# A change to a kernel

A Trainium2 kernel in raw Bass. Each change is traced through the code before it is run; then its result is given, and at the end why.

## The inputs

The reference program's inputs, by name, type and shape:

~~~text
x: float32 [128, 128, 128]
adj: float32 [128, 128]
L0_gnn_edge_bias: float32 [128, 128]
L0_gnn_gate_weight: float32 [128, 1]
L0_gnn_bias_gate: float32 [128, 1]
L0_gnn_out_edge_bias: float32 [128, 128]
L0_gnn_out_gate_weight: float32 [128, 1]
L0_gnn_out_bias_gate: float32 [128, 1]
L0_gnn_loop_gate: float32 [128, 1]
L1_gnn_Wg0: float32 [128, 128]
L1_gnn_bg0: float32 [128]
L1_gnn_Wg1: float32 [128, 128]
L1_gnn_bg1: float32 [128]
L1_gnn_Wih: float32 [4, 512, 128]
L1_gnn_Whh: float32 [4, 512, 128]
L1_gnn_bih: float32 [4, 512]
L1_gnn_bhh: float32 [4, 512]
L2_gnn_W1: float32 [256, 128]
L2_gnn_b1: float32 [256]
L2_gnn_g1: float32 [256]
L2_gnn_be1: float32 [256]
L2_gnn_W2: float32 [128, 256]
L2_gnn_b2: float32 [128]
L2_gnn_g2: float32 [128]
L2_gnn_be2: float32 [128]
L3_gnn_W: float32 [128, 384]
~~~

## The kernel

This version passes the check below. Parts that the changes do not touch are left out, as marked.

~~~python
from contextlib import ExitStack
import concourse.bass as bass
from concourse import mybir
F32 = mybir.dt.float32
ALU = mybir.AluOpType
ACT = mybir.ActivationFunctionType
AX = mybir.AxisListType.X
B, N, D = 128, 128, 128
GB = 4
S = 2
NIT = B // (GB * S)
NG = B // GB
C = GB * N
H1 = 2
NH, HD = 4, 32
EPS = 1e-5
MASKED = -3.0e38
MAXW = 4
GI, GF, GG, GO = range(4)
class Steps:
    def __init__(self, *names):
        self.at = {n: k + 1 for k, n in enumerate(names)}
        self.total = len(names)
    def done(self, it, name):
        return it * self.total + (self.total + self.at[name])
    def done_before(self, it, name):
        return it * self.total + self.at[name]
UNITS = [(1, 0, N, 0, GB // 2), (1, 0, N, GB // 2, GB // 2)]
UNITS += [(p, j, N // p, 0, GB) for p in range(2, MAXW + 1) for j in range(p)]
NU = len(UNITS)
PRE_PE = Steps("gates", "in", "out", "x1t", "xw0", "ax0", "xw1", "ax1")
PRE_DVE = Steps("gates", "in", "acc_in", "out", "acc_out", "y", "stats", "aggr", "x1", "xw0", "xw1")
PRE_ACT = Steps("gates", "loop", "x1t", "h1", "h2")
PRE_POOL = Steps("veps", "rstd")
CELL_PE = Steps(*[f"{u}{x}" for u in range(NU) for x in ("ig", "fo")])
CELL_ACT = Steps(*[f"{u}{x}" for u in range(NU) for x in (("i", "g", "o", "t") if UNITS[u][1] == 0 else ("i", "g", "f", "o", "t"))])
CELL_DVE = Steps(*[f"{u}{x}" for u in range(NU) for x in (("c", "h") if UNITS[u][1] == 0 else ("ig", "fc", "c", "h"))])
POST_PE = Steps("hT", "agg", "w1a", "w1b")
POST_DVE = Steps("y", "stats", "aggr", "x2", "bna", "bnb")
POST_ACT = Steps("agg")
POST_POOL = Steps("veps", "rstd")
KEEP = Steps("keep")
MLP_PE = Steps("w1a", "w1b", "w2")
MLP_ACT = Steps("h0", "h1", "out")
MLP_DVE = Steps("bn")
FILL = {
# ... lines 47 to 57 left out
SHIFT = {"pre": 1, "keep": 0, "post": -1}
IN_PE, IN_ACT = Steps("zt"), Steps("z", "x3")
IN_DVE, IN_POOL = Steps("y", "stats", "aggr"), Steps("veps", "rstd", "mr", "shift")
QKV_PE, QKV_ACT = Steps("x3t", "q", "k", "v"), Steps("x3t", "q", "k", "v")
ATT_PE = Steps("sc0", "sc1", "sc2", "sc3", "pt0", "pt1", "pv0", "pt2", "pv1", "pt3", "pv2", "pv3")
ATT_ACT = Steps("exp0", "exp1", "pt0", "exp2", "pt1", "exp3", "pt2", "pt3")
ATT_DVE = Steps("m0", "max0", "m1", "max1", "m2", "max2", "m3", "max3")
ATT_POOL = Steps("sub0", "sub1", "sub2", "sub3")
SAVE_ACT = Steps("x3k")
OUT_DVE, OUT_POOL, OUT_ACT = Steps("rec", "att", "stats", "aggr"), Steps("y", "veps", "rstd", "mr", "shift"), Steps("out")
def exists(it):
    return not isinstance(it, int) or 0 <= it < NIT
def over(eng, body, ahead=1):
    for it in range(-ahead, 1):
        body(it)
    with eng.Fori(1, NIT - ahead) as it:
        body(it)
    for it in range(NIT - ahead, NIT + 1):
        body(it)
def build(nc, t, out):
    x2_dram = nc.dram_tensor("x2_dram", (N, B, D), F32, kind="Internal").ap()
    with ExitStack() as top:
        def sb(name, shape, ctx=top):
            return ctx.enter_context(nc.sbuf_tensor(name, shape, F32))
        def sem(name, ctx=top):
            return ctx.enter_context(nc.semaphore(name))
        def flat(ap):
            return ap.rearrange("p a b -> p (a b)")
        bank = [top.enter_context(nc.psum_tensor(f"bank{k}", [128, 512], F32)) for k in range(8)]
# ... lines 87 to 92 left out
        w3 = sb("w3", [128, 3 * D])
        mask = sb("mask", [128, 128])
# ... lines 95 to 100 left out
        def settle(eng):
            eng.sem_inc(carrier, 1)
        with ExitStack() as one:
# ... lines 104 to 146 left out
                    def _(sp):
                        for dst, src in loads:
                            sp.dma_start(dst[:], src).then_inc(consts_in, 16)
                        sp.dma_start(gate_b[:, 0:2], t["gate_b"]).then_inc(consts_in, 16)
                        sp.wait_ge(consts_in, 16 * (len(loads) + 1))
                    @block.gpsimd
                    def _(pool):
                        pool.memset(ident[:], 0.0).then_inc(pool_set, 1)
                        pool.memset(minus_half[:], -0.5).then_inc(pool_set, 1)
                        pool.wait_ge(pool_set, 2)
                        pool.affine_select(out=ident[:], in_=ident[:], compare_op=ALU.not_equal, fill=1.0, base=0,
                                           pattern=[[-1, 128]], channel_multiplier=1).then_inc(pool_set, 1)
                        pool.memset(gate_b[:, 2:3], 0.0).then_inc(pool_set, 1)
                        pool.wait_ge(dve_set, 11)
                        pool.tensor_tensor(deg[:, 4:5], deg[:, 3:4], minus_half[:, 0:1], ALU.pow).then_inc(pool_set, 1)
                    @block.vector
                    def _(dve):
                        done = [0]
                        def step(ins):
                            done[0] += 1
                            ins.then_inc(dve_set, 1)
                            dve.wait_ge(dve_set, done[0])
                        dve.wait_ge(consts_in, 16 * (len(loads) + 1))
                        dve.wait_ge(pool_set, 3)
                        step(nc.vector.tensor_scalar(tmp[:], adjT[:], 0.0, None, ALU.is_gt))
                        step(nc.vector.scalar_tensor_tensor(tmp2[:], adjT[:], 0.0, tmp[:], ALU.min, ALU.add))
                        step(nc.vector.tensor_tensor(w_inT[:], tmp2[:], adjT[:], ALU.mult))
                        step(nc.vector.tensor_scalar(tmp[:], adj[:], 0.0, None, ALU.is_gt))
                        step(nc.vector.scalar_tensor_tensor(origin[:], adj[:], 0.0, tmp[:], ALU.min, ALU.add))
                        step(nc.vector.tensor_tensor(w_outT[:], origin[:], adjT[:], ALU.mult))
                        step(nc.vector.tensor_tensor(an[:], adj[:], ident[:], ALU.add))
                        step(nc.vector.reduce_sum(deg[:, 0:1], an[:], AX))
                        step(nc.vector.tensor_tensor(tmp[:], adjT[:], ident[:], ALU.add))
                        step(nc.vector.tensor_tensor(tmp2[:], ident[:], an[:], ALU.mult))
                        nc.vector.reduce_sum(deg[:, 1:2], tmp[:], AX)
                        nc.vector.reduce_sum(deg[:, 2:3], tmp2[:], AX).then_inc(dve_link, 1)
                        dve.wait_ge(dve_link, 1)
                        nc.vector.tensor_tensor(deg[:, 5:6], deg[:, 1:2], deg[:, 2:3], ALU.subtract).then_inc(dve_link, 1)
                        dve.wait_ge(dve_link, 2)
                        step(nc.vector.tensor_tensor(deg[:, 3:4], deg[:, 0:1], deg[:, 5:6], ALU.add))
                        step(nc.vector.tensor_scalar(mask[:], adj[:], 0.0, MASKED, ALU.is_equal, ALU.mult))
                        step(nc.vector.tensor_tensor(b_cell[:], bih[:], bhh[:], ALU.add))
                        dve.wait_ge(pool_set, 5)
                        step(nc.vector.tensor_scalar(tmp[:], ident[:], deg[:, 4:5], None, ALU.mult))
                        dve.wait_ge(pe_set, 1)
                        step(nc.vector.tensor_scalar(a_hatT[:], bank[0][:, 0:128], deg[:, 4:5], None, ALU.mult))
                    @block.tensor
                    def _(pe):
                        pe.wait_ge(dve_set, 14)
                        pe.matmul(bank[0][:, 0:128], an[:], tmp[:], start=True, stop=True).then_inc(pe_set, 1)
# ... lines 197 to 203 left out
            PB = [bank[0], bank[1]]
            QB = [bank[2], bank[3]]
            PT, QT = [tile[0], tile[1]], [tile[2], tile[3]]
            GATE = [[bank[4], bank[5]], [bank[6], bank[7]]]
# ... lines 208 to 225 left out
                def _(sp):
                    for s in range(S):
                        sp.sem_inc(x2_out[s], 16)
                        sp.sem_inc(agg_out[s], 16)
                    def body(it):
                        if exists(it - 1):
                            for s in range(S):
                                sp.wait_ge(post_dve[s], POST_DVE.done(it - 1, "x2"))
                                settle(sp)
                                sp.dma_start(x2_dram[:, group(it - 1, s), :], x2[s][:]).then_inc(x2_out[s], 16)
                                sp.wait_ge(post_act[s], POST_ACT.done(it - 1, "agg"))
                                settle(sp)
                                sp.dma_start(agg_all[:, group(it - 1, s), :], agg[s][:]).then_inc(agg_out[s], 16)
                        if exists(it + 2):
                            for s in range(S):
                                sp.wait_ge(pre_dve[s], PRE_DVE.done_before(it + 2, "y"))
                                settle(sp)
                                sp.wait_ge(pre_pe[s], PRE_PE.done_before(it + 2, "gates"))
                                settle(sp)
                                sp.dma_start(x_t[s][:], t["x_t"][:, group(it + 2, s), :]).then_inc(x_in[s], 16)
                                sp.dma_start(x_f[s][:], t["x_f"][:, group(it + 2, s), :]).then_inc(x_in[s], 16)
                    for it in (-2, -1, 0):
                        body(it)
                    with sp.Fori(1, NIT - 2) as it:
                        body(it)
                    for it in (NIT - 2, NIT - 1, NIT):
                        body(it)
                    for s in range(S):
                        sp.wait_ge(agg_out[s], 16 * NIT + 16)
                        sp.wait_ge(x2_out[s], 16 * NIT + 16)
# ... lines 256 to 346 left out
                    def piece(stage, it, s, name):
                        if stage != "keep":
                            (pre if stage == "pre" else post)(it, s, name)
# ... lines 350 to 510 left out
                    def piece(stage, it, s, name):
                        if stage != "keep":
                            (pre if stage == "pre" else post)(it, s, name)
                    over(dve, body_of(cell, piece))
                @block.gpsimd
                def _(pool):
                    for s in range(S):
                        pool.sem_inc(pre_pool[s], PRE_POOL.total)
                        pool.sem_inc(keep_pool[s], KEEP.total)
                        pool.sem_inc(post_pool[s], POST_POOL.total)
                    def rstd(r, mv, done, steps, it):
                        settle(pool)
                        pool.tensor_scalar(r[:], mv[:, :, 1], EPS, None, ALU.add).then_inc(done, 1)
                        pool.wait_ge(done, steps.done(it, "veps"))
                        pool.tensor_tensor(r[:], r[:], minus_half[:], ALU.pow).then_inc(done, 1)
                    def piece(stage, it, s, name):
                        if stage == "pre" and name == "stats":
                            pool.wait_ge(pre_dve[s], PRE_DVE.done(it, "aggr"))
                            rstd(ln_r[s], ln_mv[s], pre_pool[s], PRE_POOL, it)
                        elif name == "stats":
                            pool.wait_ge(post_dve[s], POST_DVE.done(it, "aggr"))
                            rstd(post_r[s], post_mv[s], post_pool[s], POST_POOL, it)
                        elif name == "keep":
                            pool.wait_ge(post_dve[s], POST_DVE.done_before(it, "y"))
                            settle(pool)
                            pool.wait_ge(pre_dve[s], PRE_DVE.done(it, "x1"))
                            settle(pool)
                            pool.tensor_copy(x1k[s][:], x1[s][:]).then_inc(keep_pool[s], 1)
                    over(pool, body_of(lambda it, s, u, inside: inside(), piece))
# ... lines 540 to 562 left out
        def bn_pool(pool, s_dve, s_pool, n, var, scale):
            pool.wait_ge(s_dve, n)
            pool.tensor_scalar(scale, var, EPS, None, ALU.add).then_inc(s_pool, 1)
            pool.wait_ge(s_pool, 1)
            pool.tensor_tensor(scale, scale, minus_half[:, 0:n], ALU.pow).then_inc(s_pool, 1)
# ... lines 568 to 578 left out
                def _(pool):
                    bn_pool(pool, bn1_dve, bn1_pool, H1, bn1_mv[:, :, 1], bn1_scale[:])
                @block.tensor
                def _(pe):
                    for s in range(S):
                        pe.sem_inc(mlp_pe[s], MLP_PE.total)
                    with pe.Fori(0, NIT) as it:
                        for s in range(S):
                            for h in range(H1):
                                pe.wait_ge(mlp_act[s], MLP_ACT.done_before(it, f"h{h}"))
                                settle(pe)
                                pe.matmul(W1B[s][h][:], w1T[:, h * 128:(h + 1) * 128], cols(it, s), start=True,
                                          stop=True).then_inc(mlp_pe[s], 1)
                        for s in range(S):
                            pe.wait_ge(mlp_act[s], MLP_ACT.done_before(it, "out"))
                            pe.wait_ge(mlp_dve[s], MLP_DVE.done_before(it, "bn"))
                            for h in range(H1):
                                pe.wait_ge(mlp_act[s], MLP_ACT.done(it, f"h{h}"))
                                last = pe.matmul(W2B[s][:], w2T[:, h, :], hid1[s][:, h, :], start=(h == 0),
                                                 stop=(h == H1 - 1))
                            last.then_inc(mlp_pe[s], 1)
                @block.scalar
                def _(act):
                    for s in range(S):
                        act.sem_inc(mlp_act[s], MLP_ACT.total)
                    act.wait_ge(bn1_dve, BN1_DONE)
                    with act.Fori(0, NIT) as it:
                        for s in range(S):
                            for h, name in enumerate(("w1a", "w1b")):
                                act.wait_ge(mlp_pe[s], MLP_PE.done(it, name))
                                act.activation(hid1[s][:, h, :], W1B[s][h][:], ACT.Relu, bias=bn1_shift[:, h:h + 1],
                                               scale=bn1_scale[:, h:h + 1]).then_inc(mlp_act[s], 1)
                        for s in range(S):
                            act.wait_ge(mlp_dve[s], MLP_DVE.done(it, "bn"))
                            settle(act)
                            act.activation(cols(it, s), W2B[s][:].rearrange("p (b n) -> p b n", b=GB),
                                           ACT.Copy).then_inc(mlp_act[s], 1)
                @block.vector
                def _(dve):
                    for s in range(S):
                        dve.sem_inc(mlp_dve[s], MLP_DVE.total)
                    n = bn_dve(dve, bn1_dve, bn1_pool, H1, [bn1_stats[:, h, :, :].rearrange("p a b -> p (a b)") for h in range(H1)],
                               [bn1_mv[:, h, :] for h in range(H1)], bn1_par[:, 0, :], bn1_par[:, 1, :], bn1_par[:, 2, :],
                               bn1_scale[:], bn1_shift[:])
                    assert n == BN1_DONE
                    with dve.Fori(0, NIT) as it:
                        for s in range(S):
                            dve.wait_ge(mlp_pe[s], MLP_PE.done(it, "w2"))
                            settle(dve)
                            dve.bn_stats(bn2_stats[:, bass.ds(it * S + s, 1), :].rearrange("p a b -> p (a b)"),
                                         W2B[s][:]).then_inc(mlp_dve[s], 1)
        with ExitStack() as three:
            def sb3(name, shape):
                return sb(name, shape, three)
            bn2_dve, bn2_pool = sem("bn2_dve", three), sem("bn2_pool", three)
            ones_set = sem("ones_set", three)
            x2_in, out_done = ([sem(f"{n}{s}", three) for s in range(S)] for n in ("x2_in", "out_done"))
            in_pe, in_act, in_dve, in_pool, qkv_pe, qkv_act, att_pe, att_act, att_dve, att_pool, save_act, out_dve, out_pool, out_act = (
                [sem(f"{n}{s}", three) for s in range(S)]
                for n in ("in_pe", "in_act", "in_dve", "in_pool", "qkv_pe", "qkv_act", "att_pe", "att_act", "att_dve",
                          "att_pool", "save_act", "out_dve", "out_pool", "out_act"))
            x2b = [sb3(f"x2b{s}", [128, GB, D]) for s in range(S)]
            z, ya, yc, x3, x3k, x3T, qT, kT, fin = ([sb3(f"{n}{s}", [128, GB, D]) for s in range(S)]
                                                    for n in ("z", "ya", "yc", "x3_", "x3k", "x3T", "qT", "kT", "fin"))
            v = [sb3(f"v{s}", [128, GB, NH, HD + 1]) for s in range(S)]
            pr = [[sb3(f"pr{s}{h}", [128, GB, N]) for h in range(NH)] for s in range(S)]
            prT = [sb3(f"prT{k}", [128, GB, N]) for k in range(2)]
            mx = [sb3(f"mx{s}", [128, NH, GB]) for s in range(S)]
            rec = [sb3(f"rec{s}", [128, GB, NH]) for s in range(S)]
            in_s, out_s = ([sb3(f"{n}{s}", [128, GB, 6]) for s in range(S)] for n in ("in_s", "out_s"))
            in_mv, out_mv = ([sb3(f"{n}{s}", [128, GB, 2]) for s in range(S)] for n in ("in_mv", "out_mv"))
            in_r, out_r, in_mr, out_mr, in_sh, out_sh = ([sb3(f"{n}{s}", [128, GB]) for s in range(S)]
                                                         for n in ("in_r", "out_r", "in_mr", "out_mr", "in_sh", "out_sh"))
            PTB = [tile[0], tile[1]]
            OB = [bank[6 + k][:, 0:2 * NH * (HD + 1)].rearrange("p (b h e) -> p b h e", b=2, h=NH) for k in range(2)]
            SB, ST = bank[2:6], tile[2:6]
            X3T_T, Q_B, K_B, V_B, Z_T = 0, 1, 2, 1, 0
            BN2_DONE = 1 + 5
            SCALE = float(1.0 / HD ** 0.5)
            def group3(it, s):
                return bass.ds(it * (S * GB) + s * GB, GB)
            def shift(it, s, n):
                return it + (s + n) // S, (s + n) % S
            def halves(slot):
                def body(it):
                    for s in range(S):
                        for h in range(NH):
                            slot(it, s, h)
                return body
            def each(it, s, n, piece, *args):
                jt, js = shift(it, s, n)
                if exists(jt):
                    piece(jt, js, *args)
            def head(it, s, h, lag, piece):
                n = (h - lag) // NH
                each(it, s, n, piece, (h - lag) % NH)
            with nc.Block() as block:
                @block.sync
                def _(sp):
                    for s in range(S):
                        sp.sem_inc(out_done[s], 16)
                    def load(it, s):
                        sp.wait_ge(in_dve[s], IN_DVE.done_before(it, "y"))
                        settle(sp)
                        sp.dma_start(x2b[s][:], x2_dram[:, group3(it, s), :]).then_inc(x2_in[s], 16)
                    def store(it, s):
                        sp.wait_ge(out_act[s], OUT_ACT.done(it, "out"))
                        settle(sp)
                        sp.dma_start(out[:, group3(it, s), :], fin[s][:]).then_inc(out_done[s], 16)
                    def body(it):
                        for s in range(S):
                            each(it, s, 4, load)
                            each(it, s, -2, store)
                    over(sp, body, 2)
                    for s in range(S):
                        sp.wait_ge(out_done[s], 16 * NIT + 16)
                @block.gpsimd
                def _(pool):
                    for sems, steps in ((in_pool, IN_POOL), (att_pool, ATT_POOL), (out_pool, OUT_POOL)):
                        for s in range(S):
                            pool.sem_inc(sems[s], steps.total)
                    for s in range(S):
                        pool.memset(v[s][:, :, :, HD:HD + 1], 1.0).then_inc(ones_set, 1)
                    bn_pool(pool, bn2_dve, bn2_pool, 1, bn2_mv[:, 1:2], bn2_scale[:])
                    def scale_shift(r, mr, sh, mv, done, steps, it):
                        settle(pool)
                        pool.tensor_scalar(r[:], mv[:, :, 1], EPS, None, ALU.add).then_inc(done, 1)
                        pool.wait_ge(done, steps.done(it, "veps"))
                        pool.tensor_tensor(r[:], r[:], minus_half[:], ALU.pow).then_inc(done, 1)
                        pool.wait_ge(done, steps.done(it, "rstd"))
                        pool.tensor_tensor(mr[:], r[:], mv[:, :, 0], ALU.mult).then_inc(done, 1)
                        pool.wait_ge(done, steps.done(it, "mr"))
                        settle(pool)
                        pool.tensor_scalar(sh[:], mr[:], -1.0, None, ALU.mult).then_inc(done, 1)
                    def sub(it, s, h):
                        pool.wait_ge(att_dve[s], ATT_DVE.done(it, f"max{h}"))
                        pool.tensor_tensor(pr[s][h][:], pr[s][h][:], mx[s][:, h, :].unsqueeze(2).broadcast_to([128, GB, N]),
                                           ALU.subtract).then_inc(att_pool[s], 1)
                    def in_norm(it, s):
                        pool.wait_ge(in_act[s], IN_ACT.done_before(it, "x3"))
                        pool.wait_ge(in_dve[s], IN_DVE.done(it, "aggr"))
                        scale_shift(in_r[s], in_mr[s], in_sh[s], in_mv[s], in_pool[s], IN_POOL, it)
                    def residual(it, s):
                        pool.wait_ge(save_act[s], SAVE_ACT.done(it, "x3k"))
                        pool.wait_ge(out_dve[s], OUT_DVE.done(it, "att"))
                        pool.tensor_tensor(yc[s][:], yc[s][:], x3k[s][:], ALU.add).then_inc(out_pool[s], 1)
                    def last_norm(it, s):
                        pool.wait_ge(out_act[s], OUT_ACT.done_before(it, "out"))
                        pool.wait_ge(out_dve[s], OUT_DVE.done(it, "aggr"))
                        scale_shift(out_r[s], out_mr[s], out_sh[s], out_mv[s], out_pool[s], OUT_POOL, it)
                    def slot(it, s, h):
                        if h == 3:
                            each(it, s, -1, residual)
                        each(it, s, 0, sub, h)
                        if h == 0:
                            each(it, s, 2, in_norm)
                        if h == 1:
                            each(it, s, -2, last_norm)
                    over(pool, halves(slot), 2)
                @block.tensor
                def _(pe):
# ... lines 740 to 742 left out
                    def turn_tile(dst, src):
                        for b in range(GB):
                            last = pe.transpose(dst[:, b, :], src[:, b, :], ident[:])
                        return last
                    def other(it, s, sems, steps, name):
                        if s:
                            pe.wait_ge(sems[0], steps.done(it, name))
                        else:
                            pe.wait_ge(sems[1], steps.done_before(it, name))
                    def zt(it, s):
                        pe.wait_ge(qkv_act[s], QKV_ACT.done_before(it, "x3t"))
                        other(it, s, in_dve, IN_DVE, "y")
                        pe.wait_ge(in_act[s], IN_ACT.done(it, "z"))
                        turn_tile(ST[Z_T], z[s]).then_inc(in_pe[s], 1)
                    def x3t(it, s):
                        if isinstance(it, int) and (it, s) == (0, 0):
                            pe.wait_ge(in_dve[1], IN_DVE.done(it, "y"))
                        other(it, s, att_dve, ATT_DVE, "m0")
                        pe.wait_ge(in_act[s], IN_ACT.done(it, "x3"))
                        turn_tile(ST[X3T_T], x3[s]).then_inc(qkv_pe[s], 1)
                    def q(it, s):
                        other(it, s, att_dve, ATT_DVE, "m1")
                        pe.wait_ge(qkv_act[s], QKV_ACT.done(it, "x3t"))
                        pe.matmul(SB[Q_B][:], w3[:, 0:D], flat(x3T[s][:]), start=True, stop=True).then_inc(qkv_pe[s], 1)
                    def k(it, s):
                        other(it, s, att_dve, ATT_DVE, "m2")
                        pe.matmul(SB[K_B][:], w3[:, D:2 * D], flat(x3T[s][:]), start=True, stop=True).then_inc(qkv_pe[s], 1)
                    def vee(it, s):
                        pe.wait_ge(qkv_act[s], QKV_ACT.done(it, "q"))
                        for b in range(GB):
                            last = pe.matmul(ST[V_B][:, b, :], x3T[s][:, b, :], w3[:, 2 * D:3 * D], start=True, stop=True)
                        last.then_inc(qkv_pe[s], 1)
                    def scores(it, s):
                        pe.wait_ge(qkv_act[s], QKV_ACT.done(it, "v"))
                        if exists(it + 1):
                            pe.wait_ge(in_dve[s], IN_DVE.done(it + 1, "y"))
                        other(it, s, att_dve, ATT_DVE, "m3")
                        for b in range(GB):
                            for h in range(NH):
                                ins = pe.matmul(ST[h][:, b, :], qT[s][h * HD:(h + 1) * HD, b, :],
                                                kT[s][h * HD:(h + 1) * HD, b, :], start=True, stop=True)
                                if b == GB - 1:
                                    ins.then_inc(att_pe[s], 1)
                    def turn(it, s, h):
                        if h < 2:
                            other(it, s, att_act, ATT_ACT, f"pt{h + 2}")
                        pe.wait_ge(att_act[s], ATT_ACT.done(it, f"exp{h}"))
                        turn_tile(PTB[h % 2], pr[s][h]).then_inc(att_pe[s], 1)
                    def values(it, s, h):
                        if h == 0:
                            other(it, s, out_dve, OUT_DVE, "att")
                            pe.wait_ge(qkv_act[s], QKV_ACT.done(it, "v"))
                        pe.wait_ge(att_act[s], ATT_ACT.done(it, f"pt{h}"))
                        for b in range(GB):
                            last = pe.matmul(OB[b // 2][:, b % 2, h, :], prT[h % 2][:, b, :], v[s][:, b, h, :],
                                             start=True, stop=True)
                        last.then_inc(att_pe[s], 1)
                    def slot(it, s, h):
                        if h == 0:
                            each(it, s, 0, scores)
                        if h == 1:
                            each(it, s, 1, x3t)
                        if h == 2:
                            each(it, s, 1, q)
                            each(it, s, 3, zt)
                        if h == 3:
                            each(it, s, 1, k)
                            each(it, s, 1, vee)
                        head(it, s, h, 2, turn)
                        head(it, s, h, 3, values)
                    pe.wait_ge(ones_set, S)
                    over(pe, halves(slot), 2)
                @block.scalar
                def _(act):
                    for sems, steps in ((in_act, IN_ACT), (qkv_act, QKV_ACT), (att_act, ATT_ACT), (save_act, SAVE_ACT),
                                        (out_act, OUT_ACT)):
                        for s in range(S):
                            act.sem_inc(sems[s], steps.total)
                    act.wait_ge(bn2_dve, BN2_DONE)
                    def norm(dst, src, r, sh):
                        for b in range(GB):
                            last = act.activation(dst[:, b, :], src[:, b, :], ACT.Identity, bias=sh[:, b:b + 1],
                                                  scale=r[:, b:b + 1])
                        return last
                    def batch_norm(it, s):
                        act.wait_ge(in_pe[s], IN_PE.done_before(it, "zt"))
                        settle(act)
                        act.activation(z[s][:], agg_all[:, group3(it, s), :], ACT.Identity, bias=bn2_shift[:, 0:1],
# ... lines 831 to 837 left out
                    def keep(it, s):
                        act.wait_ge(out_pool[s], OUT_POOL.done_before(it, "y"))
                        act.wait_ge(in_act[s], IN_ACT.done(it, "x3"))
                        act.activation(x3k[s][:], x3[s][:], ACT.Copy).then_inc(save_act[s], 1)
                    def copy(it, s, name, dst, src):
                        act.wait_ge(qkv_pe[s], QKV_PE.done(it, name))
                        act.activation(dst, src, ACT.Copy).then_inc(qkv_act[s], 1)
                    def x3t(it, s):
                        copy(it, s, "x3t", x3T[s][:], ST[X3T_T])
                    def q(it, s):
                        copy(it, s, "q", qT[s][:], ST[Q_B])
                    def k(it, s):
                        copy(it, s, "k", kT[s][:], ST[K_B])
                    def vee(it, s):
                        copy(it, s, "v", v[s][:, :, :, 0:HD], ST[V_B].rearrange("p b (h e) -> p b h e", h=NH))
                    def exp(it, s, h):
                        act.wait_ge(att_pool[s], ATT_POOL.done(it, f"sub{h}"))
                        act.activation(pr[s][h][:], pr[s][h][:], ACT.Exp).then_inc(att_act[s], 1)
                    def turned(it, s, h):
                        act.wait_ge(att_pe[s], ATT_PE.done(it, f"pt{h}"))
                        act.activation(prT[h % 2][:], PTB[h % 2], ACT.Copy).then_inc(att_act[s], 1)
                    def last_norm(it, s):
                        act.wait_ge(out_pool[s], OUT_POOL.done(it, "shift"))
                        act.wait_ge(out_done[s], it * 16 + 16)
                        settle(act)
                        norm(fin[s], yc[s], out_r[s], out_sh[s]).then_inc(out_act[s], 1)
                    def slot(it, s, h):
                        if h == 3:
                            each(it, s, 1, k)
                            each(it, s, 1, vee)
                        head(it, s, h, 1, exp)
                        if h < 3:
                            each(it, s, 1, (None, x3t, q)[h]) if h else None
                        head(it, s, h, 2, turned)
                        if h == 0:
                            each(it, s, 3, batch_norm)
                            each(it, s, 0, keep)
                        if h == 2:
                            each(it, s, 2, in_norm)
                        if h == 3:
                            each(it, s, -2, last_norm)
                    over(act, halves(slot), 2)
                @block.vector
                def _(dve):
# ... lines 882 to 887 left out
                    def norm_stats(it, y, st, mv, done, steps):
                        settle(dve)
                        for b in range(GB):
                            last = dve.bn_stats(st[:, b, :], y[:, b, :])
                        last.then_inc(done, 1)
                        dve.wait_ge(done, steps.done(it, "stats"))
                        settle(dve)
                        for b in range(GB):
                            last = dve.bn_aggr(mv[:, b, :], st[:, b, :])
                        last.then_inc(done, 1)
                    def residual(it, s):
                        dve.wait_ge(in_act[s], IN_ACT.done_before(it, "x3"))
                        dve.wait_ge(x2_in[s], it * 16 + 16)
                        dve.wait_ge(in_pe[s], IN_PE.done(it, "zt"))
                        dve.tensor_tensor(ya[s][:], ST[Z_T], x2b[s][:], ALU.add).then_inc(in_dve[s], 1)
                    def in_stats(it, s):
                        dve.wait_ge(in_dve[s], IN_DVE.done(it, "y"))
                        norm_stats(it, ya[s], in_s[s], in_mv[s], in_dve[s], IN_DVE)
                    def mask_max(it, s, h):
                        dve.wait_ge(att_pe[s], ATT_PE.done(it, f"sc{h}"))
                        dve.scalar_tensor_tensor(pr[s][h][:], ST[h], SCALE, mask[:].unsqueeze(1).broadcast_to([128, GB, N]),
                                                 ALU.mult, ALU.add).then_inc(att_dve[s], 1)
                        dve.wait_ge(att_dve[s], ATT_DVE.done(it, f"m{h}"))
                        dve.reduce_max(mx[s][:, h, :], pr[s][h][:], AX).then_inc(att_dve[s], 1)
                    def over_sums(it, s):
                        dve.wait_ge(att_pe[s], ATT_PE.done(it, "pv3"))
                        settle(dve)
                        for k in range(2):
# ... lines 916 to 924 left out
                    def out_stats(it, s):
                        dve.wait_ge(out_pool[s], OUT_POOL.done(it, "y"))
                        norm_stats(it, yc[s], out_s[s], out_mv[s], out_dve[s], OUT_DVE)
                    def slot(it, s, h):
                        if h == 3:
                            each(it, s, 3, residual)
                        each(it, s, 0, mask_max, h)
                        if h == 0:
                            each(it, s, 2, in_stats)
                        if h == 1:
                            each(it, s, -2, out_stats)
                        if h == 2:
                            each(it, s, -1, over_sums)
                    over(dve, halves(slot), 2)
def kernel(**inputs):
# ... lines 940 to 944 left out
    def gates_last(b):
        return b.reshape(MAXW, 4, 128).transpose(2, 0, 1).reshape(128, MAXW * 4)
# ... lines 947 to 962 left out
    t = {k: nc.dram_tensor(f"in_{k}", arrays[f"in_{k}"].shape, F32, kind="ExternalInput").ap() for k in lay}
    out = nc.dram_tensor("out_dram", (N, B, D), F32, kind="ExternalOutput").ap()
# ... lines 965 to 968 left out
~~~

## The check

Each version is built for the chip and then run in the instruction-level simulator with its race detector on. The run must end, and the outputs must be finite and agree with the reference within bounds. A version can fail by a data race, a semaphore race, a deadlock, NaN or inf, wrong values, a read of memory that it has not written, or a refusal by the build. The simulator fills memory that was never written with NaN and refuses most reads of bytes that still belong to an earlier tile.

## Change 1, to the kernel above

~~~diff
--- before.py
+++ after.py
@@ -58,8 +58,8 @@
 SHIFT = {"pre": 1, "keep": 0, "post": -1}
 IN_PE, IN_ACT = Steps("zt"), Steps("z", "x3")
 IN_DVE, IN_POOL = Steps("y", "stats", "aggr"), Steps("veps", "rstd", "mr", "shift")
-QKV_PE, QKV_ACT = Steps("x3t", "q", "k", "v"), Steps("x3t", "q", "k", "v")
-ATT_PE = Steps("sc0", "sc1", "sc2", "sc3", "pt0", "pt1", "pv0", "pt2", "pv1", "pt3", "pv2", "pv3")
+QKV_PE, QKV_ACT = Steps("x3t", "k", "q", "v"), Steps("x3t", "k", "q", "v")
+ATT_PE = Steps("sc0", "sc1", "sc2", "pt0", "sc3", "pt1", "pv0", "pt2", "pv1", "pt3", "pv2", "pv3")
 ATT_ACT = Steps("exp0", "exp1", "pt0", "exp2", "pt1", "exp3", "pt2", "pt3")
 ATT_DVE = Steps("m0", "max0", "m1", "max1", "m2", "max2", "m3", "max3")
 ATT_POOL = Steps("sub0", "sub1", "sub2", "sub3")
@@ -631,19 +631,20 @@
             def sb3(name, shape):
                 return sb(name, shape, three)
             bn2_dve, bn2_pool = sem("bn2_dve", three), sem("bn2_pool", three)
-            ones_set = sem("ones_set", three)
+            fixed_set = sem("fixed_set", three)
             x2_in, out_done = ([sem(f"{n}{s}", three) for s in range(S)] for n in ("x2_in", "out_done"))
             in_pe, in_act, in_dve, in_pool, qkv_pe, qkv_act, att_pe, att_act, att_dve, att_pool, save_act, out_dve, out_pool, out_act = (
                 [sem(f"{n}{s}", three) for s in range(S)]
                 for n in ("in_pe", "in_act", "in_dve", "in_pool", "qkv_pe", "qkv_act", "att_pe", "att_act", "att_dve",
                           "att_pool", "save_act", "out_dve", "out_pool", "out_act"))
             x2b = [sb3(f"x2b{s}", [128, GB, D]) for s in range(S)]
-            z, ya, yc, x3, x3k, x3T, qT, kT, fin = ([sb3(f"{n}{s}", [128, GB, D]) for s in range(S)]
-                                                    for n in ("z", "ya", "yc", "x3_", "x3k", "x3T", "qT", "kT", "fin"))
+            z, ya, yc, x3, x3k, x3T, qT, fin = ([sb3(f"{n}{s}", [128, GB, D]) for s in range(S)]
+                                                    for n in ("z", "ya", "yc", "x3_", "x3k", "x3T", "qT", "fin"))
+            kH = [sb3(f"kH{s}", [128, GB, NH, N]) for s in range(S)]
             v = [sb3(f"v{s}", [128, GB, NH, HD + 1]) for s in range(S)]
-            pr = [[sb3(f"pr{s}{h}", [128, GB, N]) for h in range(NH)] for s in range(S)]
-            prT = [sb3(f"prT{k}", [128, GB, N]) for k in range(2)]
-            mx = [sb3(f"mx{s}", [128, NH, GB]) for s in range(S)]
+            pr = [[sb3(f"pr{s}{b}", [128, NH, N]) for b in range(GB)] for s in range(S)]
+            prT = [sb3(f"prT{k}", [128, NH, N]) for k in range(2)]
+            mx = [sb3(f"mx{s}", [128, GB, NH]) for s in range(S)]
             rec = [sb3(f"rec{s}", [128, GB, NH]) for s in range(S)]
             in_s, out_s = ([sb3(f"{n}{s}", [128, GB, 6]) for s in range(S)] for n in ("in_s", "out_s"))
             in_mv, out_mv = ([sb3(f"{n}{s}", [128, GB, 2]) for s in range(S)] for n in ("in_mv", "out_mv"))
@@ -652,7 +653,7 @@
             PTB = [tile[0], tile[1]]
             OB = [bank[6 + k][:, 0:2 * NH * (HD + 1)].rearrange("p (b h e) -> p b h e", b=2, h=NH) for k in range(2)]
             SB, ST = bank[2:6], tile[2:6]
-            X3T_T, Q_B, K_B, V_B, Z_T = 0, 1, 2, 1, 0
+            X3T_T, K_B, Q_B, V_B, Z_T = 3, 0, 1, 1, 2
             BN2_DONE = 1 + 5
             SCALE = float(1.0 / HD ** 0.5)
             def group3(it, s):
@@ -662,16 +663,16 @@
             def halves(slot):
                 def body(it):
                     for s in range(S):
-                        for h in range(NH):
-                            slot(it, s, h)
+                        for b in range(GB):
+                            slot(it, s, b)
                 return body
             def each(it, s, n, piece, *args):
                 jt, js = shift(it, s, n)
                 if exists(jt):
                     piece(jt, js, *args)
-            def head(it, s, h, lag, piece):
-                n = (h - lag) // NH
-                each(it, s, n, piece, (h - lag) % NH)
+            def graph(it, s, b, lag, piece):
+                n = (b - lag) // GB
+                each(it, s, n, piece, (b - lag) % GB)
             with nc.Block() as block:
                 @block.sync
                 def _(sp):
@@ -698,7 +699,8 @@
                         for s in range(S):
                             pool.sem_inc(sems[s], steps.total)
                     for s in range(S):
-                        pool.memset(v[s][:, :, :, HD:HD + 1], 1.0).then_inc(ones_set, 1)
+                        pool.memset(v[s][:, :, :, HD:HD + 1], 1.0).then_inc(fixed_set, 1)
+                        pool.memset(kH[s][:], 0.0).then_inc(fixed_set, 1)
                     bn_pool(pool, bn2_dve, bn2_pool, 1, bn2_mv[:, 1:2], bn2_scale[:])
                     def scale_shift(r, mr, sh, mv, done, steps, it):
                         settle(pool)
@@ -710,9 +712,9 @@
                         pool.wait_ge(done, steps.done(it, "mr"))
                         settle(pool)
                         pool.tensor_scalar(sh[:], mr[:], -1.0, None, ALU.mult).then_inc(done, 1)
-                    def sub(it, s, h):
-                        pool.wait_ge(att_dve[s], ATT_DVE.done(it, f"max{h}"))
-                        pool.tensor_tensor(pr[s][h][:], pr[s][h][:], mx[s][:, h, :].unsqueeze(2).broadcast_to([128, GB, N]),
+                    def sub(it, s, b):
+                        pool.wait_ge(att_dve[s], ATT_DVE.done(it, f"max{b}"))
+                        pool.tensor_tensor(pr[s][b][:], pr[s][b][:], mx[s][:, b, :].unsqueeze(2).broadcast_to([128, NH, N]),
                                            ALU.subtract).then_inc(att_pool[s], 1)
                     def in_norm(it, s):
                         pool.wait_ge(in_act[s], IN_ACT.done_before(it, "x3"))
@@ -726,13 +728,13 @@
                         pool.wait_ge(out_act[s], OUT_ACT.done_before(it, "out"))
                         pool.wait_ge(out_dve[s], OUT_DVE.done(it, "aggr"))
                         scale_shift(out_r[s], out_mr[s], out_sh[s], out_mv[s], out_pool[s], OUT_POOL, it)
-                    def slot(it, s, h):
-                        if h == 3:
+                    def slot(it, s, b):
+                        if b == 3:
                             each(it, s, -1, residual)
-                        each(it, s, 0, sub, h)
-                        if h == 0:
+                        each(it, s, 0, sub, b)
+                        if b == 0:
                             each(it, s, 2, in_norm)
-                        if h == 1:
+                        if b == 1:
                             each(it, s, -2, last_norm)
                     over(pool, halves(slot), 2)
                 @block.tensor
@@ -750,67 +752,68 @@
                         else:
                             pe.wait_ge(sems[1], steps.done_before(it, name))
                     def zt(it, s):
-                        pe.wait_ge(qkv_act[s], QKV_ACT.done_before(it, "x3t"))
                         other(it, s, in_dve, IN_DVE, "y")
+                        if not isinstance(it, int) or S * it + s >= 3:
+                            jt, js = shift(it, s, -3)
+                            pe.wait_ge(att_dve[js], ATT_DVE.done(jt, "m2"))
                         pe.wait_ge(in_act[s], IN_ACT.done(it, "z"))
                         turn_tile(ST[Z_T], z[s]).then_inc(in_pe[s], 1)
                     def x3t(it, s):
-                        if isinstance(it, int) and (it, s) == (0, 0):
-                            pe.wait_ge(in_dve[1], IN_DVE.done(it, "y"))
-                        other(it, s, att_dve, ATT_DVE, "m0")
+                        pe.wait_ge(att_dve[s], ATT_DVE.done_before(it, "m3"))
+                        other(it, s, qkv_act, QKV_ACT, "x3t")
                         pe.wait_ge(in_act[s], IN_ACT.done(it, "x3"))
                         turn_tile(ST[X3T_T], x3[s]).then_inc(qkv_pe[s], 1)
+                    def k(it, s):
+                        other(it, s, att_dve, ATT_DVE, "m0")
+                        pe.wait_ge(qkv_act[s], QKV_ACT.done(it, "x3t"))
+                        pe.matmul(SB[K_B][:], w3[:, D:2 * D], flat(x3T[s][:]), start=True, stop=True).then_inc(qkv_pe[s], 1)
                     def q(it, s):
                         other(it, s, att_dve, ATT_DVE, "m1")
-                        pe.wait_ge(qkv_act[s], QKV_ACT.done(it, "x3t"))
                         pe.matmul(SB[Q_B][:], w3[:, 0:D], flat(x3T[s][:]), start=True, stop=True).then_inc(qkv_pe[s], 1)
-                    def k(it, s):
-                        other(it, s, att_dve, ATT_DVE, "m2")
-                        pe.matmul(SB[K_B][:], w3[:, D:2 * D], flat(x3T[s][:]), start=True, stop=True).then_inc(qkv_pe[s], 1)
                     def vee(it, s):
                         pe.wait_ge(qkv_act[s], QKV_ACT.done(it, "q"))
                         for b in range(GB):
                             last = pe.matmul(ST[V_B][:, b, :], x3T[s][:, b, :], w3[:, 2 * D:3 * D], start=True, stop=True)
                         last.then_inc(qkv_pe[s], 1)
-                    def scores(it, s):
-                        pe.wait_ge(qkv_act[s], QKV_ACT.done(it, "v"))
-                        if exists(it + 1):
+                    def scores(it, s, b):
+                        if b == 0:
+                            pe.wait_ge(qkv_act[s], QKV_ACT.done(it, "q"))
+                        if b == 1:
+                            pe.wait_ge(qkv_act[s], QKV_ACT.done(it, "v"))
+                        if b == 2 and exists(it + 1):
                             pe.wait_ge(in_dve[s], IN_DVE.done(it + 1, "y"))
-                        other(it, s, att_dve, ATT_DVE, "m3")
-                        for b in range(GB):
-                            for h in range(NH):
-                                ins = pe.matmul(ST[h][:, b, :], qT[s][h * HD:(h + 1) * HD, b, :],
-                                                kT[s][h * HD:(h + 1) * HD, b, :], start=True, stop=True)
-                                if b == GB - 1:
-                                    ins.then_inc(att_pe[s], 1)
-                    def turn(it, s, h):
-                        if h < 2:
-                            other(it, s, att_act, ATT_ACT, f"pt{h + 2}")
-                        pe.wait_ge(att_act[s], ATT_ACT.done(it, f"exp{h}"))
-                        turn_tile(PTB[h % 2], pr[s][h]).then_inc(att_pe[s], 1)
-                    def values(it, s, h):
-                        if h == 0:
+                        if b == 3:
+                            jt, js = shift(it, s, 1)
+                            if exists(jt):
+                                pe.wait_ge(qkv_act[js], QKV_ACT.done(jt, "x3t"))
+                            else:
+                                other(it, s, att_dve, ATT_DVE, "m3")
+                        pe.matmul(SB[b][:], qT[s][:, b, :], flat(kH[s][:, b]), start=True, stop=True).then_inc(att_pe[s], 1)
+                    def turn(it, s, b):
+                        if b < 2:
+                            other(it, s, att_act, ATT_ACT, f"pt{b + 2}")
+                        pe.wait_ge(att_act[s], ATT_ACT.done(it, f"exp{b}"))
+                        turn_tile(PTB[b % 2], pr[s][b]).then_inc(att_pe[s], 1)
+                    def values(it, s, b):
+                        if b == 0:
                             other(it, s, out_dve, OUT_DVE, "att")
                             pe.wait_ge(qkv_act[s], QKV_ACT.done(it, "v"))
-                        pe.wait_ge(att_act[s], ATT_ACT.done(it, f"pt{h}"))
-                        for b in range(GB):
-                            last = pe.matmul(OB[b // 2][:, b % 2, h, :], prT[h % 2][:, b, :], v[s][:, b, h, :],
+                        pe.wait_ge(att_act[s], ATT_ACT.done(it, f"pt{b}"))
+                        for h in range(NH):
+                            last = pe.matmul(OB[b // 2][:, b % 2, h, :], prT[b % 2][:, h, :], v[s][:, b, h, :],
                                              start=True, stop=True)
                         last.then_inc(att_pe[s], 1)
-                    def slot(it, s, h):
-                        if h == 0:
-                            each(it, s, 0, scores)
-                        if h == 1:
-                            each(it, s, 1, x3t)
-                        if h == 2:
-                            each(it, s, 1, q)
+                    def slot(it, s, b):
+                        if b == 0:
+                            each(it, s, 0, scores, 0)
+                        if b == 3:
                             each(it, s, 3, zt)
-                        if h == 3:
-                            each(it, s, 1, k)
-                            each(it, s, 1, vee)
-                        head(it, s, h, 2, turn)
-                        head(it, s, h, 3, values)
-                    pe.wait_ge(ones_set, S)
+                        each(it, s, 1, (x3t, k, q, vee)[b])
+                        graph(it, s, b, 2, turn)
+                        if b < 3:
+                            each(it, s, 0, scores, b + 1)
+                        graph(it, s, b, 3, values)
+                    pe.wait_ge(fixed_set, 2 * S)
                     over(pe, halves(slot), 2)
                 @block.scalar
                 def _(act):
@@ -819,6 +822,7 @@
                         for s in range(S):
                             act.sem_inc(sems[s], steps.total)
                     act.wait_ge(bn2_dve, BN2_DONE)
+                    act.wait_ge(fixed_set, 2 * S)
                     def norm(dst, src, r, sh):
                         for b in range(GB):
                             last = act.activation(dst[:, b, :], src[:, b, :], ACT.Identity, bias=sh[:, b:b + 1],
@@ -844,37 +848,37 @@
                         act.activation(dst, src, ACT.Copy).then_inc(qkv_act[s], 1)
                     def x3t(it, s):
                         copy(it, s, "x3t", x3T[s][:], ST[X3T_T])
+                    def k(it, s):
+                        act.wait_ge(qkv_pe[s], QKV_PE.done(it, "k"))
+                        for h in range(NH):
+                            rows = slice(h * HD, (h + 1) * HD)
+                            last = act.activation(kH[s][rows, :, h, :], ST[K_B][rows], ACT.Copy)
+                        last.then_inc(qkv_act[s], 1)
                     def q(it, s):
                         copy(it, s, "q", qT[s][:], ST[Q_B])
-                    def k(it, s):
-                        copy(it, s, "k", kT[s][:], ST[K_B])
                     def vee(it, s):
                         copy(it, s, "v", v[s][:, :, :, 0:HD], ST[V_B].rearrange("p b (h e) -> p b h e", h=NH))
-                    def exp(it, s, h):
-                        act.wait_ge(att_pool[s], ATT_POOL.done(it, f"sub{h}"))
-                        act.activation(pr[s][h][:], pr[s][h][:], ACT.Exp).then_inc(att_act[s], 1)
-                    def turned(it, s, h):
-                        act.wait_ge(att_pe[s], ATT_PE.done(it, f"pt{h}"))
-                        act.activation(prT[h % 2][:], PTB[h % 2], ACT.Copy).then_inc(att_act[s], 1)
+                    def exp(it, s, b):
+                        act.wait_ge(att_pool[s], ATT_POOL.done(it, f"sub{b}"))
+                        act.activation(pr[s][b][:], pr[s][b][:], ACT.Exp).then_inc(att_act[s], 1)
+                    def turned(it, s, b):
+                        act.wait_ge(att_pe[s], ATT_PE.done(it, f"pt{b}"))
+                        act.activation(prT[b % 2][:], PTB[b % 2], ACT.Copy).then_inc(att_act[s], 1)
                     def last_norm(it, s):
                         act.wait_ge(out_pool[s], OUT_POOL.done(it, "shift"))
                         act.wait_ge(out_done[s], it * 16 + 16)
                         settle(act)
                         norm(fin[s], yc[s], out_r[s], out_sh[s]).then_inc(out_act[s], 1)
-                    def slot(it, s, h):
-                        if h == 3:
-                            each(it, s, 1, k)
-                            each(it, s, 1, vee)
-                        head(it, s, h, 1, exp)
-                        if h < 3:
-                            each(it, s, 1, (None, x3t, q)[h]) if h else None
-                        head(it, s, h, 2, turned)
-                        if h == 0:
+                    def slot(it, s, b):
+                        graph(it, s, b, 1, exp)
+                        each(it, s, 1, (x3t, k, q, vee)[b])
+                        graph(it, s, b, 2, turned)
+                        if b == 0:
                             each(it, s, 3, batch_norm)
                             each(it, s, 0, keep)
-                        if h == 2:
+                        if b == 2:
                             each(it, s, 2, in_norm)
-                        if h == 3:
+                        if b == 3:
                             each(it, s, -2, last_norm)
                     over(act, halves(slot), 2)
                 @block.vector
@@ -903,12 +907,12 @@
                     def in_stats(it, s):
                         dve.wait_ge(in_dve[s], IN_DVE.done(it, "y"))
                         norm_stats(it, ya[s], in_s[s], in_mv[s], in_dve[s], IN_DVE)
-                    def mask_max(it, s, h):
-                        dve.wait_ge(att_pe[s], ATT_PE.done(it, f"sc{h}"))
-                        dve.scalar_tensor_tensor(pr[s][h][:], ST[h], SCALE, mask[:].unsqueeze(1).broadcast_to([128, GB, N]),
+                    def mask_max(it, s, b):
+                        dve.wait_ge(att_pe[s], ATT_PE.done(it, f"sc{b}"))
+                        dve.scalar_tensor_tensor(pr[s][b][:], ST[b], SCALE, mask[:].unsqueeze(1).broadcast_to([128, NH, N]),
                                                  ALU.mult, ALU.add).then_inc(att_dve[s], 1)
-                        dve.wait_ge(att_dve[s], ATT_DVE.done(it, f"m{h}"))
-                        dve.reduce_max(mx[s][:, h, :], pr[s][h][:], AX).then_inc(att_dve[s], 1)
+                        dve.wait_ge(att_dve[s], ATT_DVE.done(it, f"m{b}"))
+                        dve.reduce_max(mx[s][:, b, :], pr[s][b][:], AX).then_inc(att_dve[s], 1)
                     def over_sums(it, s):
                         dve.wait_ge(att_pe[s], ATT_PE.done(it, "pv3"))
                         settle(dve)
@@ -925,15 +929,15 @@
                     def out_stats(it, s):
                         dve.wait_ge(out_pool[s], OUT_POOL.done(it, "y"))
                         norm_stats(it, yc[s], out_s[s], out_mv[s], out_dve[s], OUT_DVE)
-                    def slot(it, s, h):
-                        if h == 3:
+                    def slot(it, s, b):
+                        each(it, s, 0, mask_max, b)
+                        if b == 3:
                             each(it, s, 3, residual)
-                        each(it, s, 0, mask_max, h)
-                        if h == 0:
+                        if b == 0:
                             each(it, s, 2, in_stats)
-                        if h == 1:
+                        if b == 1:
                             each(it, s, -2, out_stats)
-                        if h == 2:
+                        if b == 2:
                             each(it, s, -1, over_sums)
                     over(dve, halves(slot), 2)
 def kernel(**inputs):
~~~

### Trace

1. Hunks, in order.
- Steps tables: QKV_PE and QKV_ACT become x3t, k, q, v; ATT_PE moves "pt0" ahead of "sc3".
- Buffers: `ones_set` becomes `fixed_set`; kT goes; kH[s] [128, GB, NH, N] comes; pr, prT, mx are indexed by graph.
- Bank map: X3T_T=3 (bank5), K_B=0 (bank2), Q_B=V_B=1 (bank3), Z_T=2 (bank4).
- `head` becomes `graph`, with the same lag arithmetic.
- Pool: memset of kH; `sub` and its slot go by b.
- PE: new waits in zt, x3t, k, q, scores; scores are one matmul per graph; values loop over h; slot reordered.
- ACT: wait on fixed_set; k makes four copies into kH; slot reordered.
- DVE: mask_max by b; residual moves after mask_max.

2. Arithmetic and shapes. `kH[s][:, b]` is [128, 4, 128], flattened to 512 columns, one 2 KiB bank. kH holds head h's K only in rows 32h..32h+31 and zeros elsewhere, so contracting qT[s][:, b, :] over 128 rows gives per-head scores as [query, (h, key)]. `ST[b]` read as [128, 4, 128] matches pr[s][b] [128, NH, N]. `mx[s][:, b, :]` is [128, NH], broadcast to [128, NH, N]. The transposes give prT [key, h, query]; values use `prT[b % 2][:, h, :]` with `v[s][:, b, h, :]` into `OB[b // 2][:, b % 2, h, :]`, the same OB layout. The result is sound.

3. Operand legality and first writers. The k copies read PSUM rows at 0, 32, 64, 96 and write SBUF rows of the same quadrants, fp32, shape [32, GB, 128] on both sides. Who writes the zero rows before sc0? `pool.memset(kH[s][:], 0.0).then_inc(fixed_set, 1)`: Pool makes 2 increments per s, total 4. ACT and PE both wait for `2 * S` = 4, the final count, so no partial set of increments passes. The memsets come before bn_pool, which gates nothing ahead of them. Net space is 16 KiB of kH less 4 KiB of kT, +12 KiB; the printed phase-three buffers come to about 77 KiB, and the top total is partly unprinted.

4. Step order against issue order. Let u = 2*it + s. PE slot u:
- b0: sc0(u), x3t(u+1), pt2(u-1), sc1(u), pv1(u-1)
- b1: k(u+1), pt3(u-1), sc2(u), pv2(u-1)
- b2: q(u+1), pt0(u), sc3(u), pv3(u-1)
- b3: zt(u+3), vee(u+1), pt1(u), pv0(u)

For one u this reads sc0, sc1, sc2, pt0, sc3, pt1, pv0, pt2, pv1, pt3, pv2, pv3, exactly ATT_PE. QKV order is x3t, k, q, v. ACT gives exp0, exp1, pt0, exp2, pt1, exp3, pt2, pt3, exactly ATT_ACT, and x3t, k, q, v. The four k copies raise one increment on the last; the Trainium skill's tensor engine page calls ScalarE strict FIFO, so q's count covers them all.

5. Bank2. sc0(u) is read by m0(u); k(u+1) waits `other(it, s, att_dve, ATT_DVE, "m0")`, which is unit u (s=1: att_dve[0] same trip; s=0: att_dve[1] previous trip). sc0(u+1) waits for ACT "q"(u+1), beyond "k". Both hand-overs are guarded.

6. Bank3. q(u+1) waits m1(u). Is x3T ready for q, whose x3t wait was removed? k, just earlier on PE, waits `QKV_ACT.done(it, "x3t")`. vee(u+1) waits ACT q, and sc1(u+1) waits ACT v, so bank3 goes q, v, sc1 without overlap.

7. Bank4. zt(u+3) follows sc2(u): `shift(it, s, -3)` names u, "m2". Example: in slot u=5 (it=2, s=1), zt is (4, 0); the shift gives (2, 1), right. zt for units 0, 1, 2 skip the wait; no scores precede them, and `other(... in_dve ... "y")` orders them against the residual before. sc2(u+1) must follow residual(u+3): `IN_DVE.done(it + 1, "y")` is two units on, which is u+3. For u=0, y(2) covers all earlier ones.

8. Bank4 at the end. NIT is 16, last units 30 and 31, where exists(it+1) is false and sc2 has no own wait. For sc2(30), is m2(29) done? k(31), earlier in b1, waits m0(30), and DVE passed `dve.wait_ge(att_dve[s], ATT_DVE.done(it, f"m{b}"))` for m2(29) before that. For sc2(31) there is no k(32); but pt2(30) in b0 waits exp2(30), which waits sub2(30), which waits max2(30), after m2(30). Ordered through the chain.

9. Bank5. x3t(u+1) waits `ATT_DVE.done_before(it, "m3")`, the same s one trip back, u-1, the last score there. sc3(u) waits ACT x3t(u+1); at u=31 that does not exist and the else branch waits m3(30). The removed (0,0) wait on in_dve[1] protected Z_T sharing a bank with X3T_T; they are now banks 4 and 5, so nothing remains for it to guard.

10. SBUF reuse. qT and kH of parity s are rewritten for u+1 after the q and k matmuls, which follow sc3(u-1) on PE (matmuls complete in program order, as the skill's tensor engine page states). v(u+1): the vee matmul at b3 follows pv3(u-1) at b2. prT[0]: pt0(u) follows pv2(u-1), pt2(u) follows pv0(u); prT[1]: pt1(u) follows pv3(u-1), pt3(u) follows pv1(u). pr[s][b]: m_b(u) waits sc_b(u), issued after pt_b(u-2). PTB reuse: pt0 and pt1 have explicit waits; exp2 and exp3 counts lie beyond ACT's pt0 and pt1. OB: pv0(u) waits att(u-1); pv3 is the last step before over_sums.

11. Deadlock search, slot u.
- PE x3t(u+1) needs x3(u+1), ACT slot u-1 b2, and m3(u-1), whose sc3 has issued.
- k needs m0(u) from sc0(u); q needs m1(u) from sc1(u).
- sc2 needs y(u+2): DVE slot u-1 b3, fed by zt(u+2) of PE slot u-1 b3.
- sc3 needs ACT x3t(u+1) at b0, behind exp3(u-1) only, whose sub3 follows Pool's residual(u-2); that needs att(u-2), fed by pv3(u-2) in PE slot u-1 b2.
- DVE m2 precedes over_sums(u-1), and of DVE's slot u steps zt(u+3) waits only m2. The moved residual(u+3) follows m3(u), whose sc3 is before zt on PE.
- pt0 needs exp0, from sub0 and max0; pv3(u-1) needs ACT pt3 at b1, behind k(u+1), already issued.
Does ACT b3 vee(u+1) wait round a cycle? exp2(u) needs sc2(u), PE's vee needs ACT q at b2; all earlier. Prologue slot -3 starts zt(0), inside over(..., 2). No cycle appears.

12. ACT's in_norm and DVE's over_sums bodies are left out or partly so; their names and step tables are unchanged, and no judgement is made on unseen waits.

13. Forecast: a pass. The riskiest new access is sc2 and zt sharing bank4, closed by the m2 wait in zt, the y(it+1) wait in scores, and at unit 31 the exp2(30) chain. No certain or possible fault was met in the printed lines.

Verdict before the run: it passes the check (chance of passing: 88 in 100).

### Result

The version passed the check.

## Why change 1 passed

A near version deadlocked:

~~~text
DeadlockException: Deadlock detected!
simulate(): machine quiescent with 16 timeline(s) still parked — deadlock:
  core 0 I-3277: parked on SemWait { wait: SyncWait { sync_type: semaphore, id: 156, ant_name: Some("in_dve1"), wait_mode: sem_ge_imm, wait_value: Some(7), wait_reg: None }, receive_overhead_ns: 0 }
  core 0 I-3404: parked on SemWait { wait: SyncWait { sync_type: semaphore, id: 167, ant_name: Some("att_dve0"), wait_mode: sem_ge_imm, wait_value: Some(12), wait_reg: None }, receive_overhead_ns: 35 }
[cut]
~~~

From that version to this one:

~~~diff
--- before.py
+++ after.py
@@ -760,5 +760,5 @@
                         turn_tile(ST[Z_T], z[s]).then_inc(in_pe[s], 1)
                     def x3t(it, s):
-                        other(it, s, att_dve, ATT_DVE, "m3")
+                        pe.wait_ge(att_dve[s], ATT_DVE.done_before(it, "m3"))
                         other(it, s, qkv_act, QKV_ACT, "x3t")
                         pe.wait_ge(in_act[s], IN_ACT.done(it, "x3"))
@@ -787,5 +787,6 @@
                             if exists(jt):
                                 pe.wait_ge(qkv_act[js], QKV_ACT.done(jt, "x3t"))
-                            other(it, s, att_dve, ATT_DVE, "m3")
+                            else:
+                                other(it, s, att_dve, ATT_DVE, "m3")
                         pe.matmul(SB[b][:], qT[s][:, b, :], flat(kH[s][:, b]), start=True, stop=True).then_inc(att_pe[s], 1)
                     def turn(it, s, b):
~~~

The fragile place is `x3t` on PE. It is issued one slot ahead: in slot u, x3t(u+1) comes after sc0(u) but before sc1(u), sc2(u) and sc3(u). Its bank 5 was last used by sc3(u-1), so it needs m3(u-1). That is what `pe.wait_ge(att_dve[s], ATT_DVE.done_before(it, "m3"))` names: same s, one trip back.

The near version had `other(it, s, att_dve, ATT_DVE, "m3")`, which names unit u. In slot 0, x3t of (0, 1) waits for att_dve0 to reach 8 + 7 = 15, while sc1, sc2 and sc3 of unit 0 stand behind it on PE. They can never issue.

The message fits. att_dve0 at 12 is max1 of unit 0, which needs sc1; the parked instruction is likely Pool's `sub`. in_dve1 at 7 is y of (1, 1), which DVE reaches only after m3 of unit 0; its waiter is not named. The rule comes from the code: a wait in one engine's program must not need work issued later in that program.

In the earlier kernel `x3t` waited for "m0" of unit u, safe because `scores` issued all four at h == 0, before `x3t` at h == 1.

On a chip. No chip run of this version is shown, and a pass in the simulator leaves that open.

The trace in hindsight. The forecast was right. Steps 9 and 11 decided it: `done_before` gives u-1 for x3t(u+1), and step 11 notes "m3(u-1), whose sc3 has issued". Step 13 ranks bank 4 as riskiest, while the near run broke on bank 5, which step 9 had closed. One detail of step 1 is off: it lists a new wait in `q`, but `q` gained none and only lost its x3t wait, as step 6 says; The recount agrees on the PE and ACT orders, the 4 increments of `fixed_set`, the 12 KiB net growth, the (4, 0) to (2, 1) shift and units 30 and 31. The pass settles, for the simulator, the total space and the left-out ACT `in_norm` and `over_sums` bodies that step 12 set aside.

To carry over. When the pieces of a software-pipelined loop are split and interleaved on one engine, write out each slot's issue order and check that the unit named by every wait has its producer issued before that wait; here "previous unit" and "same buffer, previous trip" differed by one unit.
